# Style-modulated convolution chain followed by a LoRA feed-forward layer with residual

A Trainium2 kernel in raw Bass, and a series of changes to it. Each change is traced through the code, then its result is given.

The kernel handles 64 samples as eight octets of two halves, with five engine queues written by hand and ordered only by semaphores. A prologue computes styles, demodulation roots, blurred kernel strips, the LoRA-adjusted weights and the rows at the sequence ends. For each octet the tensor queue walks kernel taps backwards through the layers (`ps_av`, `ps_ay0`, `ps_h`), convolves the input with the resulting taps and applies the feed-forward matrix. The scalar and vector queues evacuate PSUM between those steps and split most operands into high and low parts, while GpSimd prepares strips and adds the bias rows. On the vector queue, `link` raises `ve` and waits for the new count, which orders one vector instruction after another.

## The inputs

The reference program's inputs, by name, type and shape:

~~~text
x: float32 [64, 32, 512]
cond_512: float32 [64, 64]
L0_cond_weights: float32 [4, 32, 32, 3]
L0_cond_biases: float32 [4, 32]
L0_cond_mod_w: float32 [4, 32, 64]
L0_cond_mod_b: float32 [4, 32]
L0_ffn_lora_A: float32 [8, 16, 512]
L0_ffn_lora_B: float32 [8, 512, 16]
L0_ffn_W: float32 [512, 512]
L0_ffn_bias: float32 [512]
L0_ffn_lora_weights: float32 [8]
~~~

## The kernel

This version passes the check below.

~~~python
from contextlib import ExitStack
import numpy as np
import concourse.bass as bass
from concourse import mybir
F32 = mybir.dt.float32
F32R = mybir.dt.float32r
ALU = mybir.AluOpType
ACT = mybir.ActivationFunctionType
B, C, L = 64, 32, 512
LAYERS, K, STYLE = 4, 3, 64
RANKS = 128
P = 128
POS = P // C
J = L // POS
OCT = 8
QUAD = 4
NOCT = B // OCT
HALVES = OCT // QUAD
TAPS = 6
SCALE = 1.0 / float(np.sqrt(C * K ** 2))
LORA_SCALE = 32 / 16
EPS = 1e-8
SPLIT = [(1, 0), (0, 1), (0, 0)]
BLUR = [1 / 8, 3 / 8, 3 / 8, 1 / 8]
W0T, W2T, W1F, W0F, W1T, W2F, W3F = range(7)
def build(nc, wpack, style, cols, lora_a, lora_b, wt, bias, x_blocks, x_edges, x_rows, out):
    ctx = ExitStack()
    with ctx:
        def sb(name, shape, dtype=F32):
            return ctx.enter_context(nc.sbuf_tensor(name, shape, dtype))
        def pair(name, shape):
            return [sb(f"{name}_hi", shape, F32R), sb(f"{name}_lo", shape, F32R)]
        def pb(name, shape):
            return ctx.enter_context(nc.psum_tensor(name, shape, F32))
        def sem(name):
            return ctx.enter_context(nc.semaphore(name))
        w_sb = sb("w_sb", [P, 7, K * C])
        style_sb = sb("style_sb", [STYLE, LAYERS * P + B])
        cols_sb = sb("cols_sb", [P, 9])
        lora_a_sb = sb("lora_a_sb", [P, J, POS])
        lora_b_sb = sb("lora_b_sb", [P, L])
        w_eff = sb("w_eff", [P, POS, L])
        bias_sb = sb("bias_sb", [P, L])
        x_edge = sb("x_edge", [P, 4, B])
        x_half = [sb(f"x_half{h}", [P, QUAD, J + 2]) for h in range(HALVES)]
        blur1 = sb("blur1", [P, TAPS * C])
        w1_blur = sb("w1_blur", [P, 2, K * C])
        blur1r = sb("blur1r", [P, TAPS * C])
        blur3r = sb("blur3r", [P, TAPS * C])
        s0t = sb("s0t", [P, 8 * C])
        s2t = sb("s2t", [P, 6 * C])
        s1t = sb("s1t", [P, 10 * C])
        s0t_pair = pair("s0t_pair", [P, 8 * C])
        s2t_pair = pair("s2t_pair", [P, 6 * C])
        s1t_pair = pair("s1t_pair", [P, 10 * C])
        s0f = sb("s0f", [P, 12 * C])
        s2f = sb("s2f", [P, 12 * C])
        s1f = sb("s1f", [P, 16 * C])
        s3f = sb("s3f", [P, 10 * C])
        w3_taps = sb("w3_taps", [P, 2, C])
        sty = sb("sty", [P, LAYERS, B])
        sty2 = sb("sty2", [P, LAYERS, B])
        root = sb("root", [P, LAYERS, B])
        root01 = sb("root01", [P, B])
        dem1 = sb("dem1", [P, B])
        dem2 = sb("dem2", [P, B])
        dem3 = sb("dem3", [P, B])
        eps_col = sb("eps_col", [P, 1])
        act_warm = sb("act_warm", [P, 1])
        wsq = sb("wsq", [C, LAYERS, K, POS, C])
        sc_t = sb("sc_t", [P, B])
        sc_v = sb("sc_v", [P, B])
        sc_y0 = sb("sc_y0", [P, B])
        bs_y0 = sb("bs_y0", [P, B])
        bs_v = sb("bs_v", [P, B])
        bs_t = sb("bs_t", [P, B])
        bs_end = sb("bs_end", [P, B])
        out_scale = sb("out_scale", [P, B // QUAD])
        out_const = sb("out_const", [P, B // QUAD])
        const_rep = sb("const_rep", [P, B])
        full_t = sb("full_t", [P, 2, OCT, C])
        full_v = sb("full_v", [P, 2, OCT, C])
        full_y0 = sb("full_y0", [P, 2, OCT, C])
        a_t = pair("a_t", [P, 2, OCT, C])
        a_v = pair("a_v", [P, 2, OCT, C])
        a_y0 = pair("a_y0", [P, 2, OCT, C])
        taps = sb("taps", [P, 3, POS, OCT, C])
        e_x = sb("e_x", [P, 4, B])
        e_y0 = sb("e_y0", [P, 7, B])
        e_v = sb("e_v", [P, 8, B])
        e_t = sb("e_t", [P, 8, B])
        e_const = sb("e_const", [P, B])
        e_diff = sb("e_diff", [P, 2, B])
        e_out = sb("e_out", [P, 2, P], F32R)
        ident = sb("ident", [P, P])
        y_half = [sb(f"y_half{h}", [P, 2, POS, QUAD, C], F32R) for h in range(HALVES)]
        w_pair = pair("w_pair", [P, POS, L])
        r_half = [sb(f"r_half{h}", [P, L]) for h in range(HALVES)]
        o_half = [sb(f"o_half{h}", [P, L]) for h in range(HALVES)]
        coef = sb("coef", [P, 1])
        lora_bc = sb("lora_bc", [P, L])
        w_part = sb("w_part", [P, 2, L])
        w_fold = sb("w_fold", [P, L])
        w_total = sb("w_total", [P, L])
        warm = sb("warm", [P, L], F32R)
        ones = sb("ones", [P, P])
        ps_y = [pb(f"ps_y{h}", [P, L]) for h in range(HALVES)]
        ps_z = [pb(f"ps_z{h}", [P, L]) for h in range(HALVES)]
        ps_av = pb("ps_av", [P, L])
        ps_ay0 = pb("ps_ay0", [P, L])
        ps_h = pb("ps_h", [P, L])
        ps_h4 = pb("ps_h4", [P, L])
        LORA_BANK = [ps_h, ps_h4, ps_y[1], ps_y[0]]
        e_dram = nc.dram_tensor("edge_rows", [2, 2 * POS, B, C], F32, kind="Internal").ap()
        ld_style = sem("ld_style")
        ld_cols = sem("ld_cols")
        ld_w = sem("ld_w")
        ld_xe = sem("ld_xe")
        ld_wt = sem("ld_wt")
        ld_lora_a = sem("ld_lora_a")
        ld_lora_b = sem("ld_lora_b")
        ld_bias = sem("ld_bias")
        ld_x = [sem(f"ld_x{h}") for h in range(HALVES)]
        ld_r = [sem(f"ld_r{h}") for h in range(HALVES)]
        zeroed = sem("zeroed")
        warm_ready = sem("warm_ready")
        taps_zeroed = sem("taps_zeroed")
        ident_zero = sem("ident_zero")
        ident_ready = sem("ident_ready")
        strip_t = sem("strip_t")
        strip_s1t = sem("strip_s1t")
        split_high = sem("split_high")
        split_low = sem("split_low")
        strip_f = sem("strip_f")
        ve = sem("ve")
        coef_ready = sem("coef_ready")
        sty_ready = sem("sty_ready")
        demod_in = sem("demod_in")
        squared = sem("squared")
        blur3_ready = sem("blur3_ready")
        w3_ready = sem("w3_ready")
        blur1_step = sem("blur1_step")
        blur1r_ready = sem("blur1r_ready")
        sty_mm = sem("sty_mm")
        dem_mm = sem("dem_mm")
        rooted = sem("rooted")
        lora_mm = sem("lora_mm")
        lora_added = sem("lora_added")
        w_high = sem("w_high")
        w_low = sem("w_low")
        w_parts = sem("w_parts")
        wfold_ready = sem("wfold_ready")
        wtot_mm = sem("wtot_mm")
        wtot_copied = sem("wtot_copied")
        e_in = sem("e_in")
        edge_mm = sem("edge_mm")
        e_stage = sem("e_stage")
        turned_mm = sem("turned_mm")
        lora_ready = sem("lora_ready")
        e_rows = sem("e_rows")
        edge_written = sem("edge_written")
        at_full = sem("at_full")
        at_high = sem("at_high")
        at_ready = sem("at_ready")
        av_mm = sem("av_mm")
        av_full = sem("av_full")
        av_high = sem("av_high")
        av_ready = sem("av_ready")
        ay0_mm = sem("ay0_mm")
        ay0_full = sem("ay0_full")
        ay0_high = sem("ay0_high")
        ay0_ready = sem("ay0_ready")
        h_mm = sem("h_mm")
        h_ready = sem("h_ready")
        taps_in = sem("taps_in")
        taps_moved = sem("taps_moved")
        conv_mm = [sem(f"conv_mm{h}") for h in range(HALVES)]
        y_high = [sem(f"y_high{h}") for h in range(HALVES)]
        y_low = [sem(f"y_low{h}") for h in range(HALVES)]
        ends_in = [sem(f"ends_in{h}") for h in range(HALVES)]
        z_mm = [sem(f"z_mm{h}") for h in range(HALVES)]
        r_biased = [sem(f"r_biased{h}") for h in range(HALVES)]
        r_const = [sem(f"r_const{h}") for h in range(HALVES)]
        o_ready = [sem(f"o_ready{h}") for h in range(HALVES)]
        stored = [sem(f"stored{h}") for h in range(HALVES)]
        block = ctx.enter_context(nc.Block())
        def window(strip, first, n=POS):
            return strip[:, first * C:(first + n) * C]
        def over_c(t, n=C):
            return t.unsqueeze(2).broadcast_to([P, OCT, n])
        def every_other(t, q, k0):
            return t[q, :].rearrange("c (k o) -> c k o", o=C)[:, k0:min(k0 + 5, TAPS):2, :]
        def repeated(kind):
            return w_sb[0:C, kind, :].rearrange("c (k o) -> c k o", o=C).unsqueeze(2).broadcast_to([C, K, POS, C])
        @block.sync
        def _(sp):
            sp.dma_start(style_sb[:, :], style).then_inc(ld_style, 16)
            sp.dma_start(w_sb[:, :, :].rearrange("p k f -> p (k f)"), wpack).then_inc(ld_w, 16)
            sp.dma_start(x_edge[:, :, :], x_edges).then_inc(ld_xe, 16)
            sp.dma_start(w_eff[:, :, :].rearrange("p q o -> p (q o)"), wt).then_inc(ld_wt, 16)
            sp.wait_ge(zeroed, 1)
            for h in range(HALVES):
                sp.dma_start(x_half[h][:, :, 1:1 + J], x_blocks[:, h * QUAD:(h + 1) * QUAD, :]).then_inc(ld_x[h], 16)
            for h in range(HALVES):
                sp.dma_start(r_half[h][:, :], x_rows[h * P:(h + 1) * P, :]).then_inc(ld_r[h], 16)
            def shift_taps(n):
                sp.wait_ge(h_ready, n + 1)
                sp.dma_start(taps[C:P, :, 1, :, :], taps[0:P - C, :, 0, :, :]).then_inc(taps_in, 16)
                sp.dma_start(taps[0:3 * C, 1:3, 3, :, :], taps[C:P, 0:2, 0, :, :]).then_inc(taps_in, 16)
            shift_taps(0)
            sp.wait_ge(e_rows, 1)
            for side in range(2):
                sp.dma_start(e_dram[side].rearrange("k b c -> b k c"),
                             e_out[side * B:(side + 1) * B, :, :].bitcast(F32)
                             .rearrange("b a (q c) -> b (a q) c", q=POS)).then_inc(edge_written, 16)
            def octet(i, last):
                for h in range(HALVES):
                    sp.wait_ge(y_low[h], i + 1)
                    sp.dma_start(y_half[h][0:P:P - 1, :, :, :, :].bitcast(F32).rearrange("s a q b c -> s (a q) (b c)"),
                                 e_dram[:, :, bass.ds(i * OCT + h * QUAD, QUAD), :].rearrange("s k b c -> s k (b c)")
                                 ).then_inc(ends_in[h], 16)
                    if not last:
                        sp.wait_ge(conv_mm[h], i + 1)
                        sp.dma_start(x_half[h][:, :, 1:1 + J],
                                     x_blocks[:, bass.ds((i + 1) * OCT + h * QUAD, QUAD), :]).then_inc(ld_x[h], 16)
                if not last:
                    shift_taps(i + 1)
                for h in range(HALVES):
                    sp.wait_ge(o_ready[h], i + 1)
                    sp.dma_start(out[bass.ds((i * HALVES + h) * P, P), :], o_half[h][:, :]).then_inc(stored[h], 16)
                    if not last:
                        sp.dma_start(r_half[h][:, :],
                                     x_rows[bass.ds(((i + 1) * HALVES + h) * P, P), :]).then_inc(ld_r[h], 16)
            sp.wait_ge(edge_written, 32)
            with sp.Fori(0, NOCT - 1) as i:
                octet(i, False)
            octet(NOCT - 1, True)
            for h in range(HALVES):
                sp.wait_ge(stored[h], 16 * NOCT)
        @block.gpsimd
        def _(pool):
            nc.gpsimd.memset(warm[:, :].bitcast(F32), 0.0).then_inc(warm_ready, 1)
            nc.gpsimd.memset(ones[:, :], 1.0)
            nc.gpsimd.memset(eps_col[:, :], EPS)
            for t in (blur3r, blur1r, blur1, s2t, s0t, s0f, s1t, s2f, s3f, s1f):
                nc.gpsimd.memset(t[:, :], 0.0)
            for h in range(HALVES):
                last = nc.gpsimd.memset(x_half[h][:, :, 0:J + 2:J + 1], 0.0)
            last.then_inc(zeroed, 1)
            strips = (s2t, s2t_pair), (s0t, s0t_pair), (s1t, s1t_pair)
            def low_strip(k):
                full, (high, low) = strips[k]
                pool.wait_ge(split_high, k + 1)
                nc.gpsimd.tensor_tensor(low[:, :], full[:, :], high[:, :].bitcast(F32),
                                        ALU.subtract).then_inc(split_low, 1)
                pool.wait_ge(split_low, k + 1)
            pool.wait_ge(zeroed, 1)
            pool.wait_ge(ld_w, 16)
            def place(strip, kind):
                for p in range(POS):
                    q = slice(p * C, (p + 1) * C)
                    nc.gpsimd.tensor_copy(strip[q, p * C:(p + K) * C], w_sb[q, kind, :]).then_inc(strip_t, 1)
            place(s2t, W2T)
            pool.wait_ge(strip_t, POS)
            pool.wait_ge(ld_xe, 16)
            pool.wait_ge(sty_ready, 1)
            nc.gpsimd.tensor_tensor(e_x[:, :, :], x_edge[:, :, :], sty[:, 0:1, :].broadcast_to([P, 4, B]),
                                    ALU.mult).then_inc(e_in, 1)
            pool.wait_ge(e_in, 1)
            place(s0t, W0T)
            pool.wait_ge(strip_t, 2 * POS)
            for k in range(2):
                nc.gpsimd.tensor_scalar(w1_blur[:, k, :], w_sb[:, W1F, :], 2.0 * BLUR[k], None,
                                        ALU.mult).then_inc(blur1_step, 1)
            pool.wait_ge(blur1_step, 2)
            for j in range(len(BLUR)):
                part = blur1[:, j * C:(j + K) * C]
                nc.gpsimd.tensor_tensor(part, part, w1_blur[:, 1 if j in (1, 2) else 0, :],
                                        ALU.add).then_inc(blur1_step, 1)
                pool.wait_ge(blur1_step, 3 + j)
            low_strip(0)
            low_strip(1)
            nc.gpsimd.memset(taps[:, 2, 0, :, :], 0.0)
            nc.gpsimd.memset(taps[:, 0, :, :, :], 0.0).then_inc(taps_zeroed, 1)
            pool.wait_ge(taps_zeroed, 1)
            low_strip(2)
            nc.gpsimd.memset(ident[:, :], 0.0).then_inc(ident_zero, 1)
            pool.wait_ge(ident_zero, 1)
            nc.gpsimd.affine_select(out=ident[:, :], in_=ident[:, :], compare_op=ALU.not_equal, fill=1.0, base=0,
                                    pattern=[[-1, P]], channel_multiplier=1).then_inc(ident_ready, 1)
            pool.wait_ge(ident_ready, 1)
            for q in range(POS):
                pool.wait_ge(w_high, q + 1)
                nc.gpsimd.tensor_tensor(w_pair[1][:, q, :], w_eff[:, q, :], w_pair[0][:, q, :].bitcast(F32),
                                        ALU.subtract).then_inc(w_low, 1)
                pool.wait_ge(w_low, q + 1)
            pool.wait_ge(lora_added, POS)
            for k in range(2):
                nc.gpsimd.tensor_tensor(w_part[:, k, :], w_eff[:, 2 * k, :], w_eff[:, 2 * k + 1, :],
                                        ALU.add).then_inc(w_parts, 1)
                pool.wait_ge(w_parts, k + 1)
            nc.gpsimd.tensor_tensor(w_fold[:, :], w_part[:, 0, :], w_part[:, 1, :], ALU.add).then_inc(wfold_ready, 1)
            pool.wait_ge(wfold_ready, 1)
            pool.wait_ge(ld_bias, 16)
            def octet(i):
                for h in range(HALVES):
                    pool.wait_ge(ld_r[h], 16 * (i + 1))
                    nc.gpsimd.tensor_tensor(r_half[h][:, :], r_half[h][:, :], bias_sb[:, :],
                                            ALU.add).then_inc(r_biased[h], 1)
                    pool.wait_ge(r_biased[h], i + 1)
            with pool.Fori(0, NOCT) as i:
                octet(i)
        @block.scalar
        def _(act):
            act.dma_start(cols_sb[:, :], cols).then_inc(ld_cols, 16)
            act.dma_start(lora_b_sb[:, :], lora_b).then_inc(ld_lora_b, 16)
            act.dma_start(lora_a_sb[:, :, :].rearrange("r j q -> r (j q)"), lora_a).then_inc(ld_lora_a, 16)
            act.dma_start(bias_sb[:, :], bias.broadcast_to([P, L])).then_inc(ld_bias, 16)
            act.wait_ge(zeroed, 1)
            nc.scalar.activation(act_warm[:, :], eps_col[:, :], ACT.Sqrt)
            act.wait_ge(ld_cols, 16)
            nc.scalar.mul(coef[:, :], cols_sb[:, 8:9], LORA_SCALE).then_inc(coef_ready, 1)
            act.wait_ge(coef_ready, 1)
            act.wait_ge(ld_lora_b, 16)
            nc.scalar.activation(lora_bc[:, :], lora_b_sb[:, :], ACT.Copy, scale=coef[:, 0:1]).then_inc(lora_ready, 1)
            def place(strip, at, src, n):
                for p in range(POS):
                    q = slice(p * C, (p + 1) * C)
                    nc.scalar.activation(strip[q, at(p) * C:(at(p) + n) * C].rearrange("c (k o) -> c k o", o=C),
                                         src(p, q), ACT.Copy).then_inc(strip_f, 1)
            def shift_taps(n):
                act.wait_ge(h_ready, n + 1)
                for q, rows, src, blocks in ((2, slice(64, P), slice(0, 64), slice(0, 3)),
                                             (2, slice(0, 64), slice(64, P), slice(1, 3)),
                                             (3, slice(96, P), slice(0, 32), slice(0, 3)),
                                             (1, slice(0, 32), slice(96, P), slice(1, 3))):
                    before = slice(blocks.start - 1, blocks.stop - 1) if blocks.start else blocks
                    nc.scalar.activation(taps[rows, blocks, q, :, :].rearrange("p g b c -> p g (b c)"),
                                         taps[src, before, 0, :, :].rearrange("p g b c -> p g (b c)"),
                                         ACT.Copy).then_inc(taps_moved, 1)
            def high(full, parts, full_sem, high_sem, n):
                act.wait_ge(full_sem, n + 1)
                nc.scalar.activation(parts[0][:, :, :, :], full[:, :, :, :], ACT.Copy).then_inc(high_sem, 1)
            def high_w(q):
                act.wait_ge(lora_added, q + 1)
                nc.scalar.activation(w_pair[0][:, q, :], w_eff[:, q, :], ACT.Copy).then_inc(w_high, 1)
            act.wait_ge(ld_w, 16)
            place(s0f, lambda p: p + 3, lambda p, q: w_sb[q, W0F, :].rearrange("c (k o) -> c k o", o=C), K)
            act.wait_ge(dem_mm, 1)
            nc.scalar.activation(root[:, 2, :], ps_av[:, 2 * B:3 * B], ACT.Sqrt, bias=eps_col[:, :]).then_inc(rooted, 1)
            act.wait_ge(blur3_ready, 1)
            for p in range(POS):
                q = slice(p * C, (p + 1) * C)
                nc.scalar.activation(w3_taps[q, :, :],
                                     blur3r[q, :].rearrange("c (k o) -> c k o", o=C)[:, 3 - p:6 - p:2, :],
                                     ACT.Copy).then_inc(w3_ready, 1)
            for l, kind in ((3, W3F), (0, W0F), (1, W1T)):
                nc.scalar.activation(wsq[:, l, :, :, :], repeated(kind), ACT.Square).then_inc(squared, 1)
            act.wait_ge(dem_mm, 2)
            nc.scalar.activation(root[:, 0:2, :].rearrange("p l b -> p (l b)"), ps_z[1][:, 0:2 * B],
                                 ACT.Sqrt, bias=eps_col[:, :])
            nc.scalar.activation(root[:, 3, :], ps_z[1][:, 3 * B:4 * B], ACT.Sqrt,
                                 bias=eps_col[:, :]).then_inc(rooted, 1)
            act.wait_ge(blur1r_ready, 1)
            for p in range(POS):
                q = slice(p * C, (p + 1) * C)
                first = {0: -2, 1: -1, 2: -1, 3: 0}[p]
                nc.scalar.activation(s1t[q, (first + 4) * C:(first + 7) * C].rearrange("c (k o) -> c k o", o=C),
                                     every_other(blur1r, q, 4 - p + 2 * first), ACT.Copy).then_inc(strip_s1t, 1)
            act.wait_ge(blur1_step, 2 + len(BLUR))
            place(s1f, lambda p: 2 * p + 2, lambda p, q: blur1[q, :].rearrange("c (k o) -> c k o", o=C), TAPS)
            act.wait_ge(strip_t, POS)
            nc.scalar.activation(s2t_pair[0][:, :], s2t[:, :], ACT.Copy).then_inc(split_high, 1)
            place(s2f, lambda p: p + 3, lambda p, q: w_sb[q, W2F, :].rearrange("c (k o) -> c k o", o=C), K)
            act.wait_ge(strip_t, 2 * POS)
            nc.scalar.activation(s0t_pair[0][:, :], s0t[:, :], ACT.Copy).then_inc(split_high, 1)
            act.wait_ge(strip_s1t, POS)
            nc.scalar.activation(s1t_pair[0][:, :], s1t[:, :], ACT.Copy).then_inc(split_high, 1)
            place(s3f, lambda p: p // 2 + 3, lambda p, q: every_other(blur3r, q, 3 - p + 2 * (p // 2 - 1)), 3)
            high_w(0)
            high_w(1)
            high_w(2)
            shift_taps(0)
            high(full_t, a_t, at_full, at_high, 1)
            high_w(3)
            high(full_v, a_v, av_full, av_high, 1)
            def octet(i, walk=True, start=True):
                first = isinstance(i, int) and i == 0
                for h in range(HALVES):
                    if h == 0 and walk and not first:
                        high(full_v, a_v, av_full, av_high, i + 1)
                    act.wait_ge(conv_mm[h], i + 1)
                    if not first:
                        act.wait_ge(z_mm[h], i)
                    nc.scalar.activation(y_half[h][:, 0, :, :, :].rearrange("j q b c -> j b q c"),
                                         ps_y[h][:, :].rearrange("j (b q c) -> j b q c", b=QUAD, q=POS),
                                         ACT.Copy).then_inc(y_high[h], 1)
                    if h == 0 and walk:
                        high(full_y0, a_y0, ay0_full, ay0_high, i + 1)
                if walk:
                    shift_taps(i + 1)
                if start:
                    high(full_t, a_t, at_full, at_high, i + 2)
            octet(0)
            with act.Fori(1, NOCT - 2) as i:
                octet(i)
            octet(NOCT - 2, start=False)
            octet(NOCT - 1, walk=False, start=False)
        @block.vector
        def _(dve):
            done = [0]
            def link(ins):
                done[0] += 1
                ins.then_inc(ve, 1)
                dve.wait_ge(ve, done[0])
            V = nc.vector
            dve.wait_ge(ld_w, 16)
            w2 = repeated(W2F)
            V.tensor_tensor(wsq[:, 2, :, :, :], w2, w2, ALU.mult).then_inc(demod_in, 1)
            dve.wait_ge(sty_mm, 1)
            dve.wait_ge(ld_cols, 16)
            for l in range(LAYERS):
                last = V.tensor_scalar(sty[:, l, :], ps_z[0][:, l * B:(l + 1) * B], cols_sb[:, l:l + 1], SCALE,
                                       ALU.add, ALU.mult)
            last.then_inc(sty_ready, 1)
            dve.wait_ge(sty_ready, 1)
            V.tensor_tensor(sty2[:, :, :], sty[:, :, :], sty[:, :, :], ALU.mult).then_inc(demod_in, 1)
            def blur(j, *kernels, signal=None):
                for dst, kind, gain in kernels:
                    part = dst[:, j * C:(j + K) * C]
                    last = V.scalar_tensor_tensor(part, w_sb[:, kind, :], gain * BLUR[j], part, ALU.mult, ALU.add)
                if signal is None:
                    link(last)
                else:
                    last.then_inc(signal, 1)
            dve.wait_ge(zeroed, 1)
            blur(0, (blur3r, W3F, 1.0))
            V.tensor_scalar(bs_end[:, :], sty[:, 2, :], cols_sb[:, 5:6], -2.0 * BLUR[0], ALU.mult, ALU.mult)
            blur(1, (blur3r, W3F, 1.0))
            V.tensor_scalar(bs_v[:, :], sty[:, 2, :], cols_sb[:, 5:6], 2.0, ALU.mult, ALU.mult)
            blur(2, (blur3r, W3F, 1.0))
            V.tensor_scalar(bs_t[:, :], sty[:, 3, :], cols_sb[:, 6:7], None, ALU.mult)
            blur(3, (blur3r, W3F, 1.0), signal=blur3_ready)
            V.tensor_tensor(sc_v[:, :], sty[:, 2, :], sty[:, 1, :], ALU.mult)
            dve.wait_ge(rooted, 1)
            link(V.reciprocal(dem2[:, :], root[:, 2, :]))
            link(V.tensor_tensor(sc_t[:, :], sty[:, 3, :], dem2[:, :], ALU.mult))
            def start_taps(col):
                for slot in range(2):
                    last = V.tensor_tensor(full_t[:, slot, :, :],
                                           w3_taps[:, slot, :].unsqueeze(1).broadcast_to([P, OCT, C]),
                                           over_c(sc_t[:, col]), ALU.mult)
                last.then_inc(at_full, 1)
            def low(full, parts, high_sem, ready, n):
                dve.wait_ge(high_sem, n)
                V.tensor_tensor(parts[1][:, :, :, :], full[:, :, :, :], parts[0][:, :, :, :].bitcast(F32),
                                ALU.subtract).then_inc(ready, 1)
            dve.wait_ge(w3_ready, POS)
            start_taps(slice(0, OCT))
            blur(0, (blur1r, W1T, 2.0))
            dve.wait_ge(rooted, 2)
            V.tensor_tensor(root01[:, :], root[:, 0, :], root[:, 1, :], ALU.mult)
            blur(1, (blur1r, W1T, 2.0))
            blur(2, (blur1r, W1T, 2.0))
            blur(3, (blur1r, W1T, 2.0), signal=blur1r_ready)
            def scale_av(col):
                V.tensor_tensor(full_v[:, :, :, :], ps_av[:, :].rearrange("p (s b c) -> p s b c", s=2, b=OCT),
                                sc_v[:, col].unsqueeze(1).unsqueeze(3).broadcast_to([P, 2, OCT, C]),
                                ALU.mult).then_inc(av_full, 1)
            def scale_ay0(col):
                V.tensor_tensor(full_y0[:, :, :, :], ps_ay0[:, :].rearrange("p (s b c) -> p s b c", s=2, b=OCT),
                                sc_y0[:, col].unsqueeze(1).unsqueeze(3).broadcast_to([P, 2, OCT, C]),
                                ALU.mult).then_inc(ay0_full, 1)
            def scale_h(col):
                V.tensor_tensor(taps[:, 0:2, 0, :, :], ps_h[:, :].rearrange("p (s b c) -> p s b c", s=2, b=OCT),
                                sty[:, 0, col].unsqueeze(1).unsqueeze(3).broadcast_to([P, 2, OCT, C]), ALU.mult)
                V.tensor_tensor(taps[0:C, 2, 0, :, :], ps_h4[0:C, 0:OCT * C].rearrange("p (b c) -> p b c", b=OCT),
                                sty[0:C, 0, col].unsqueeze(2).broadcast_to([C, OCT, C]),
                                ALU.mult).then_inc(h_ready, 1)
            def add_lora(q):
                dve.wait_ge(lora_mm, q + 1)
                dve.wait_ge(ld_wt, 16)
                V.tensor_tensor(w_eff[:, q, :], w_eff[:, q, :], LORA_BANK[q][:, :], ALU.add).then_inc(lora_added, 1)
            dve.wait_ge(av_mm, 1)
            scale_av(slice(0, OCT))
            V.reciprocal(dem1[:, :], root[:, 1, :])
            link(V.reciprocal(sc_y0[:, :], root01[:, :]))
            link(V.tensor_scalar(bs_y0[:, :], dem1[:, :], cols_sb[:, 4:5], None, ALU.mult))
            V.tensor_copy(e_y0[:, 0:7:3, :], bs_y0[:, :].unsqueeze(1).broadcast_to([P, 3, B]))
            dve.wait_ge(edge_mm, 1)
            two = [P, 2, B]
            y0_left, y0_right = e_y0[:, 2:6:3, :], e_y0[:, 1:5:3, :]
            for k, dst in ((0, y0_left), (1, y0_right)):
                last = V.tensor_tensor(dst, ps_y[0][:, 2 * k * B:2 * (k + 1) * B].rearrange("p (k b) -> p k b", b=B),
                                       sc_y0[:, :].unsqueeze(1).broadcast_to(two), ALU.mult)
            link(last)
            for dst in (y0_left, y0_right):
                last = V.tensor_tensor(dst, dst, bs_y0[:, :].unsqueeze(1).broadcast_to(two), ALU.add)
            last.then_inc(e_stage, 1)
            add_lora(0)
            dve.wait_ge(ay0_mm, 1)
            scale_ay0(slice(0, OCT))
            add_lora(1)
            add_lora(2)
            def end_stage(dst, src, scale, shift):
                eight = [P, 8, B]
                link(V.tensor_tensor(dst[:, :, :], src[:, :].rearrange("p (k b) -> p k b", b=B),
                                     scale[:, :].unsqueeze(1).broadcast_to(eight), ALU.mult))
                return V.tensor_tensor(dst[:, :, :], dst[:, :, :], shift[:, :].unsqueeze(1).broadcast_to(eight),
                                       ALU.add)
            dve.wait_ge(edge_mm, 2)
            link(end_stage(e_v, ps_z[0], sc_v, bs_v))
            V.tensor_tensor(e_v[0:C, 0, :], e_v[0:C, 0, :], bs_end[0:C, :], ALU.add)
            V.tensor_tensor(e_v[P - C:P, 7, :], e_v[P - C:P, 7, :], bs_end[P - C:P, :],
                            ALU.add).then_inc(e_stage, 1)
            dve.wait_ge(h_mm, 1)
            dve.wait_ge(taps_zeroed, 1)
            scale_h(slice(0, OCT))
            start_taps(slice(OCT, 2 * OCT))
            add_lora(3)
            dve.wait_ge(edge_mm, 3)
            end_stage(e_t, ps_z[1], sc_t, bs_t).then_inc(e_stage, 1)
            low(full_t, a_t, at_high, at_ready, 1)
            V.reciprocal(dem3[:, :], root[:, 3, :])
            dve.wait_ge(edge_mm, 4)
            link(V.tensor_copy(e_const[:, :], ps_z[0][:, B:2 * B]))
            V.tensor_tensor(e_diff[:, :, :], ps_z[0][:, 0:3 * B].rearrange("p (k b) -> p k b", b=B)[:, 0:3:2, :],
                            e_const[:, :].unsqueeze(1).broadcast_to(two), ALU.subtract).then_inc(e_stage, 1)
            link(V.tensor_tensor(const_rep[:, :], e_const[:, :], dem3[:, :], ALU.mult))
            dve.wait_ge(av_mm, 2)
            scale_av(slice(OCT, 2 * OCT))
            low(full_v, a_v, av_high, av_ready, 1)
            dve.wait_ge(turned_mm, 1)
            link(V.tensor_copy(e_out[:, 0, :], ps_z[1][:, 0:P]))
            V.tensor_tensor(e_out[:, 1, :], ps_z[1][:, 0:P], e_out[:, 0, :].bitcast(F32),
                            ALU.subtract).then_inc(e_rows, 1)
            for r in range(QUAD):
                q = slice(r * C, (r + 1) * C)
                V.tensor_copy(out_scale[q, :], dem3[q, r:B:QUAD])
                last = V.tensor_scalar(out_const[q, :], const_rep[q, r:B:QUAD], cols_sb[q, 7:8], None, ALU.add)
            link(last)
            def copy_w_total():
                dve.wait_ge(wtot_mm, 1)
                V.tensor_copy(w_total[:, :], ps_z[0][:, :]).then_inc(wtot_copied, 1)
                dve.wait_ge(wtot_copied, 1)
            def octet(i, walk=True, start=True):
                def col(n):
                    return slice(n * OCT, (n + 1) * OCT) if isinstance(n, int) else bass.ds(n * OCT, OCT)
                def row(t, h):
                    return t[:, bass.ds(i * HALVES + h, 1)]
                def add_const(h):
                    dve.wait_ge(r_biased[h], i + 1)
                    V.scalar_tensor_tensor(r_half[h][:, :], w_total[:, :], row(out_const, h), r_half[h][:, :],
                                           ALU.mult, ALU.add).then_inc(r_const[h], 1)
                def y_low_part(h):
                    dve.wait_ge(y_high[h], i + 1)
                    V.tensor_tensor(y_half[h][:, 1, :, :, :].rearrange("j q b c -> j b q c"),
                                    ps_y[h][:, :].rearrange("j (b q c) -> j b q c", b=QUAD, q=POS),
                                    y_half[h][:, 0, :, :, :].bitcast(F32).rearrange("j q b c -> j b q c"),
                                    ALU.subtract).then_inc(y_low[h], 1)
                first = isinstance(i, int) and i == 0
                if walk and not first:
                    dve.wait_ge(av_mm, i + 2)
                    scale_av(col(i + 1))
                    low(full_v, a_v, av_high, av_ready, i + 1)
                y_low_part(0)
                if walk:
                    dve.wait_ge(ay0_mm, i + 2)
                    scale_ay0(col(i + 1))
                    low(full_y0, a_y0, ay0_high, ay0_ready, i + 1)
                y_low_part(1)
                if first:
                    copy_w_total()
                if walk:
                    dve.wait_ge(h_mm, i + 2)
                    scale_h(col(i + 1))
                if start:
                    start_taps(col(i + 2))
                for h in range(HALVES):
                    add_const(h)
                for h in range(HALVES):
                    dve.wait_ge(z_mm[h], i + 1)
                    dve.wait_ge(r_const[h], i + 1)
                    if not (isinstance(i, int) and i == 0):
                        dve.wait_ge(stored[h], 16 * i)
                    V.scalar_tensor_tensor(o_half[h][:, :], ps_z[h][:, :], row(out_scale, h), r_half[h][:, :],
                                           ALU.mult, ALU.add).then_inc(o_ready[h], 1)
                    if start and h == 0:
                        low(full_t, a_t, at_high, at_ready, i + 2)
            octet(0)
            with dve.Fori(1, NOCT - 2) as i:
                octet(i)
            octet(NOCT - 2, start=False)
            octet(NOCT - 1, walk=False, start=False)
        @block.tensor
        def _(pe):
            mm = nc.tensor.matmul
            def keep_warm(n):
                for _ in range(n):
                    mm(ps_ay0[:, :], warm[:, 0:P], warm[:, :], start=True, stop=True)
            pe.wait_ge(warm_ready, 1)
            keep_warm(5)
            pe.wait_ge(ld_style, 16)
            for l in range(LAYERS):
                last = mm(ps_z[0][:, l * B:(l + 1) * B], style_sb[:, l * P:(l + 1) * P],
                          style_sb[:, LAYERS * P:], start=True, stop=True)
            last.then_inc(sty_mm, 1)
            def lora(q):
                mm(LORA_BANK[q][:, :], lora_a_sb[:, :, q], lora_bc[:, :],
                   start=True, stop=True).then_inc(lora_mm, 1)
            keep_warm(7)
            pe.wait_ge(demod_in, 2)
            def sum_squares(dst, l):
                for k in range(K):
                    last = mm(dst[:, l * B:(l + 1) * B], wsq[:, l, k, :, :].rearrange("i r o -> i (r o)"),
                              sty2[0:C, l, :], start=(k == 0), stop=(k == K - 1))
                return last
            sum_squares(ps_av, 2).then_inc(dem_mm, 1)
            pe.wait_ge(lora_ready, 1)
            pe.wait_ge(ld_lora_a, 16)
            lora(0)
            def walk(dst, *terms):
                passes = [(strip[pw], first, state[pm], slot) for strip, first, state, slot in terms
                          for pw, pm in (SPLIT if len(strip) == 2 else [(0, 0)])]
                for k, (strip, first, state, slot) in enumerate(passes):
                    last = mm(dst, window(strip, first), state[:, slot, :, :].rearrange("p b c -> p (b c)"),
                              start=(k == 0), stop=(k == len(passes) - 1))
                return last
            one, two = slice(0, OCT * C), slice(OCT * C, 2 * OCT * C)
            def walk_t_to_v(s2t_pair=s2t_pair, a_t=a_t):
                walk(ps_av[:, one], (s2t_pair, 0, a_t, 1))
                walk(ps_av[:, two], (s2t_pair, 2, a_t, 0)).then_inc(av_mm, 1)
            def walk_v_to_y0(s1t_pair=s1t_pair, a_v=a_v):
                walk(ps_ay0[:, one], (s1t_pair, 2, a_v, 0), (s1t_pair, 0, a_v, 1))
                walk(ps_ay0[:, two], (s1t_pair, 6, a_v, 0), (s1t_pair, 4, a_v, 1)).then_inc(ay0_mm, 1)
            def walk_y0_to_x(s0t_pair=s0t_pair, a_y0=a_y0):
                walk(ps_h4[:, one], (s0t_pair, 4, a_y0, 1))
                walk(ps_h[:, one], (s0t_pair, 0, a_y0, 0))
                walk(ps_h[:, two], (s0t_pair, 4, a_y0, 0), (s0t_pair, 0, a_y0, 1)).then_inc(h_mm, 1)
            def accumulate(*terms):
                for k, (dst, w, m) in enumerate(terms):
                    last = mm(dst, w, m, start=(k == 0), stop=(k == len(terms) - 1))
                return last
            def blocks(t, first, n, step=1):
                return t[:, first:first + (n - 1) * step + 1:step, :]
            def banked(ps, first, n, step=1):
                return blocks(ps[:, :].rearrange("p (k b) -> p k b", b=B), first, n, step)
            pe.wait_ge(strip_t, POS)
            pe.wait_ge(at_full, 1)
            walk_t_to_v([s2t], [full_t])
            for n, l in enumerate((3, 0, 1)):
                pe.wait_ge(squared, n + 1)
                last = sum_squares(ps_z[1], l)
            last.then_inc(dem_mm, 1)
            pe.wait_ge(strip_f, POS)
            pe.wait_ge(e_in, 1)
            p0 = ps_y[0]
            accumulate((banked(p0, 0, 4), window(s0f, 4), blocks(e_x, 0, 4)),
                       (banked(p0, 0, 2, 2), window(s0f, 0), blocks(e_x, 1, 2, 2)),
                       (banked(p0, 1, 2, 2), window(s0f, 8), blocks(e_x, 0, 2, 2))).then_inc(edge_mm, 1)
            lora(1)
            pe.wait_ge(av_full, 1)
            pe.wait_ge(strip_s1t, POS)
            walk_v_to_y0([s1t], [full_v])
            pe.wait_ge(e_stage, 1)
            pe.wait_ge(strip_f, 2 * POS)
            p1 = ps_z[0]
            accumulate((banked(p1, 0, 4), window(s1f, 4), blocks(e_y0, 2, 4)),
                       (banked(p1, 1, 3), window(s1f, 12), blocks(e_y0, 0, 3)))
            accumulate((banked(p1, 4, 4), window(s1f, 8), blocks(e_y0, 1, 4)),
                       (banked(p1, 4, 3), window(s1f, 0), blocks(e_y0, 4, 3))).then_inc(edge_mm, 1)
            lora(2)
            pe.wait_ge(ay0_full, 1)
            pe.wait_ge(lora_added, 2)
            walk_y0_to_x([s0t], [full_y0])
            pe.wait_ge(e_stage, 2)
            pe.wait_ge(strip_f, 3 * POS)
            p2 = ps_z[1]
            accumulate((banked(p2, 0, 8), window(s2f, 4), blocks(e_v, 0, 8)),
                       (banked(p2, 0, 3), window(s2f, 0), blocks(e_v, 5, 3)),
                       (banked(p2, 5, 3), window(s2f, 8), blocks(e_v, 0, 3)),
                       (banked(p2, 4, 2), window(s2f, 0), blocks(e_v, 2, 2)),
                       (banked(p2, 2, 2), window(s2f, 8), blocks(e_v, 4, 2)),
                       (banked(p2, 6, 1), window(s2f, 0), blocks(e_v, 1, 1)),
                       (banked(p2, 1, 1), window(s2f, 8), blocks(e_v, 6, 1)),
                       ).then_inc(edge_mm, 1)
            lora(3)
            pe.wait_ge(e_stage, 3)
            pe.wait_ge(strip_f, 4 * POS)
            accumulate(
                       (banked(p1, 0, 3), window(s3f, 4), blocks(e_t, 0, 3)),
                       (banked(p1, 0, 3), window(s3f, 2), blocks(e_t, 5, 3)),
                       (banked(p1, 0, 1), window(s3f, 0), blocks(e_t, 3, 1)),
                       (banked(p1, 1, 1), window(s3f, 0), blocks(e_t, 1, 1)),
                       (banked(p1, 2, 1), window(s3f, 6), blocks(e_t, 4, 1)),
                       (banked(p1, 1, 1), window(s3f, 6), blocks(e_t, 6, 1)),
                       ).then_inc(edge_mm, 1)
            pe.wait_ge(split_low, 3)
            pe.wait_ge(at_ready, 1)
            walk_t_to_v()
            def turn_ends():
                pe.wait_ge(e_stage, 4)
                pe.wait_ge(ident_ready, 1)
                nc.tensor.transpose(ps_z[1][:, 0:P], e_diff[:, :, :].rearrange("p s b -> p (s b)"),
                                    ident[:, :]).then_inc(turned_mm, 1)
            def sum_w():
                pe.wait_ge(wfold_ready, 1)
                mm(ps_z[0][:, :], ones[:, :], w_fold[:, :], start=True, stop=True).then_inc(wtot_mm, 1)
            def convolve(h):
                for b in range(QUAD):
                    s = h * QUAD + b
                    for g in range(3):
                        last = mm(ps_y[h][:, b * P:(b + 1) * P], x_half[h][:, b, g:g + J],
                                  taps[:, g, :, s, :], start=(g == 0), stop=(g == 2))
                last.then_inc(conv_mm[h], 1)
            def feed_forward(h):
                for q in range(POS):
                    for k, (py, pw) in enumerate(SPLIT):
                        last = mm(ps_z[h][:, :], y_half[h][:, py, q, :, :].rearrange("j b c -> j (b c)"),
                                  w_pair[pw][:, q, :], start=(q == 0 and k == 0), stop=(q == POS - 1 and k == 2))
                last.then_inc(z_mm[h], 1)
            def octet(i, last_octet):
                first_octet = isinstance(i, int) and i == 0
                if not last_octet and not first_octet:
                    pe.wait_ge(at_ready, i + 1)
                    walk_t_to_v()
                pe.wait_ge(ld_x[0], 16 * (i + 1))
                pe.wait_ge(taps_in, 32 * (i + 1))
                pe.wait_ge(taps_moved, 4 * (i + 1))
                if first_octet:
                    pe.wait_ge(lora_added, POS)
                convolve(0)
                if first_octet:
                    turn_ends()
                if not last_octet:
                    pe.wait_ge(av_ready, i + 1)
                    walk_v_to_y0()
                pe.wait_ge(ld_x[1], 16 * (i + 1))
                convolve(1)
                if first_octet:
                    sum_w()
                if not last_octet:
                    pe.wait_ge(ay0_ready, i + 1)
                    walk_y0_to_x()
                for h in range(HALVES):
                    pe.wait_ge(ends_in[h], 16 * (i + 1))
                    if first_octet and h == 0:
                        pe.wait_ge(w_low, POS)
                        pe.wait_ge(wtot_copied, 1)
                    if not first_octet:
                        pe.wait_ge(o_ready[h], i)
                    feed_forward(h)
            octet(0, False)
            with pe.Fori(1, NOCT - 1) as i:
                octet(i, False)
            octet(NOCT - 1, True)
_OUT = (B, C, L)
def kernel(**inputs):
    import concourse.bacc as bacc
    from concourse.bass_utils import run_bass_kernel_spmd
    a = {k: np.asarray(v) for k, v in inputs.items()}
    w = a["L0_cond_weights"]
    rev = w[:, :, :, ::-1]
    kinds = [w[0].transpose(0, 2, 1), w[2].transpose(0, 2, 1), w[1].transpose(0, 2, 1),
             rev[0].transpose(1, 2, 0), rev[1].transpose(1, 2, 0), rev[2].transpose(1, 2, 0),
             rev[3].transpose(1, 2, 0)]
    wpack = np.tile(np.stack(kinds, 1).reshape(C, 7 * K * C), (POS, 1))
    mod = a["L0_cond_mod_w"].transpose(2, 0, 1)
    mod = np.broadcast_to(mod[:, :, None, :], (STYLE, LAYERS, POS, C)).reshape(STYLE, LAYERS * P)
    style = np.concatenate([mod, a["cond_512"].T], 1)
    lw = np.broadcast_to(a["L0_ffn_lora_weights"][:, None], (8, 16)).reshape(P, 1)
    cols = np.concatenate([np.tile(a["L0_cond_mod_b"].T, (POS, 1)), np.tile(a["L0_cond_biases"].T, (POS, 1)), lw], 1)
    x = a["x"]
    blocks = x.reshape(B, C, J, POS).transpose(3, 1, 0, 2).reshape(P, B, J)
    arrays = {
        "wpack": wpack, "style": style, "cols": cols,
        "lora_a": a["L0_ffn_lora_A"].reshape(RANKS, L),
        "lora_b": a["L0_ffn_lora_B"].transpose(0, 2, 1).reshape(RANKS, L),
        "wt": a["L0_ffn_W"].T.reshape(P, POS * L),
        "bias": a["L0_ffn_bias"].reshape(1, L),
        "x_blocks": blocks,
        "x_edges": blocks[:, :, [0, 1, J - 2, J - 1]].transpose(0, 2, 1),
        "x_rows": x.reshape(B * C, L),
    }
    arrays = {k: np.ascontiguousarray(v) for k, v in arrays.items()}
    nc = bacc.Bacc("TRN2", target_bir_lowering=False, num_devices=1)
    args = [nc.dram_tensor(k, v.shape, F32, kind="ExternalInput").ap() for k, v in arrays.items()]
    res = nc.dram_tensor("out", (B * C, L), F32, kind="ExternalOutput").ap()
    build(nc, *args, res)
    r = run_bass_kernel_spmd(nc, [arrays], core_ids=[0])
    return r.results[0]["out"].reshape(_OUT)
~~~

## The check

Each version is built for the chip and then run in the instruction-level simulator with its race detector on. The run must end, and the outputs must be finite and agree with the reference within bounds. A version can fail by a data race (a PSUM bank conflict among them), a semaphore race, a deadlock, NaN or inf, wrong values, a read of memory that it has not written, or a refusal by the build. The simulator fills memory that was never written with NaN and refuses most reads of bytes that still belong to an earlier tile.

## Change 1, to the kernel above

~~~diff
--- before.py
+++ after.py
@@ -102,7 +102,7 @@
         w_part = sb("w_part", [P, 2, L])
         w_fold = sb("w_fold", [P, L])
         w_total = sb("w_total", [P, L])
-        warm = sb("warm", [P, L], F32R)
+        warm = sb("warm", [P, 2 * P], F32R)
         ones = sb("ones", [P, P])
         ps_y = [pb(f"ps_y{h}", [P, L]) for h in range(HALVES)]
         ps_z = [pb(f"ps_z{h}", [P, L]) for h in range(HALVES)]
@@ -319,6 +319,11 @@
             act.wait_ge(zeroed, 1)
             nc.scalar.activation(act_warm[:, :], eps_col[:, :], ACT.Sqrt)
             act.wait_ge(ld_cols, 16)
+            act.wait_ge(ld_w, 16)
+            def square(l, kind):
+                nc.scalar.activation(wsq[:, l, :, :, :], repeated(kind), ACT.Square).then_inc(squared, 1)
+            square(3, W3F)
+            square(0, W0F)
             nc.scalar.mul(coef[:, :], cols_sb[:, 8:9], LORA_SCALE).then_inc(coef_ready, 1)
             act.wait_ge(coef_ready, 1)
             act.wait_ge(ld_lora_b, 16)
@@ -344,8 +349,6 @@
             def high_w(q):
                 act.wait_ge(lora_added, q + 1)
                 nc.scalar.activation(w_pair[0][:, q, :], w_eff[:, q, :], ACT.Copy).then_inc(w_high, 1)
-            act.wait_ge(ld_w, 16)
-            place(s0f, lambda p: p + 3, lambda p, q: w_sb[q, W0F, :].rearrange("c (k o) -> c k o", o=C), K)
             act.wait_ge(dem_mm, 1)
             nc.scalar.activation(root[:, 2, :], ps_av[:, 2 * B:3 * B], ACT.Sqrt, bias=eps_col[:, :]).then_inc(rooted, 1)
             act.wait_ge(blur3_ready, 1)
@@ -354,8 +357,8 @@
                 nc.scalar.activation(w3_taps[q, :, :],
                                      blur3r[q, :].rearrange("c (k o) -> c k o", o=C)[:, 3 - p:6 - p:2, :],
                                      ACT.Copy).then_inc(w3_ready, 1)
-            for l, kind in ((3, W3F), (0, W0F), (1, W1T)):
-                nc.scalar.activation(wsq[:, l, :, :, :], repeated(kind), ACT.Square).then_inc(squared, 1)
+            square(1, W1T)
+            place(s0f, lambda p: p + 3, lambda p, q: w_sb[q, W0F, :].rearrange("c (k o) -> c k o", o=C), K)
             act.wait_ge(dem_mm, 2)
             nc.scalar.activation(root[:, 0:2, :].rearrange("p l b -> p (l b)"), ps_z[1][:, 0:2 * B],
                                  ACT.Sqrt, bias=eps_col[:, :])
@@ -483,6 +486,8 @@
                 V.tensor_tensor(w_eff[:, q, :], w_eff[:, q, :], LORA_BANK[q][:, :], ALU.add).then_inc(lora_added, 1)
             dve.wait_ge(av_mm, 1)
             scale_av(slice(0, OCT))
+            dve.wait_ge(rooted, 2)
+            link(V.tensor_tensor(root01[:, :], root[:, 0, :], root[:, 1, :], ALU.mult))
             V.reciprocal(dem1[:, :], root[:, 1, :])
             link(V.reciprocal(sc_y0[:, :], root01[:, :]))
             link(V.tensor_scalar(bs_y0[:, :], dem1[:, :], cols_sb[:, 4:5], None, ALU.mult))
@@ -517,10 +522,10 @@
             dve.wait_ge(taps_zeroed, 1)
             scale_h(slice(0, OCT))
             start_taps(slice(OCT, 2 * OCT))
-            add_lora(3)
             dve.wait_ge(edge_mm, 3)
             end_stage(e_t, ps_z[1], sc_t, bs_t).then_inc(e_stage, 1)
             low(full_t, a_t, at_high, at_ready, 1)
+            add_lora(3)
             V.reciprocal(dem3[:, :], root[:, 3, :])
             dve.wait_ge(edge_mm, 4)
             link(V.tensor_copy(e_const[:, :], ps_z[0][:, B:2 * B]))
@@ -597,9 +602,9 @@
             mm = nc.tensor.matmul
             def keep_warm(n):
                 for _ in range(n):
-                    mm(ps_ay0[:, :], warm[:, 0:P], warm[:, :], start=True, stop=True)
+                    mm(ps_ay0[:, 0:2 * P], warm[:, 0:P], warm[:, :], start=True, stop=True)
             pe.wait_ge(warm_ready, 1)
-            keep_warm(5)
+            keep_warm(17)
             pe.wait_ge(ld_style, 16)
             for l in range(LAYERS):
                 last = mm(ps_z[0][:, l * B:(l + 1) * B], style_sb[:, l * P:(l + 1) * P],
@@ -608,7 +613,7 @@
             def lora(q):
                 mm(LORA_BANK[q][:, :], lora_a_sb[:, :, q], lora_bc[:, :],
                    start=True, stop=True).then_inc(lora_mm, 1)
-            keep_warm(7)
+            keep_warm(10)
             pe.wait_ge(demod_in, 2)
             def sum_squares(dst, l):
                 for k in range(K):
@@ -619,6 +624,9 @@
             pe.wait_ge(lora_ready, 1)
             pe.wait_ge(ld_lora_a, 16)
             lora(0)
+            pe.wait_ge(squared, 2)
+            for l in (3, 0):
+                sum_squares(ps_z[1], l)
             def walk(dst, *terms):
                 passes = [(strip[pw], first, state[pm], slot) for strip, first, state, slot in terms
                           for pw, pm in (SPLIT if len(strip) == 2 else [(0, 0)])]
@@ -648,10 +656,8 @@
             pe.wait_ge(strip_t, POS)
             pe.wait_ge(at_full, 1)
             walk_t_to_v([s2t], [full_t])
-            for n, l in enumerate((3, 0, 1)):
-                pe.wait_ge(squared, n + 1)
-                last = sum_squares(ps_z[1], l)
-            last.then_inc(dem_mm, 1)
+            pe.wait_ge(squared, 3)
+            sum_squares(ps_z[1], 1).then_inc(dem_mm, 1)
             pe.wait_ge(strip_f, POS)
             pe.wait_ge(e_in, 1)
             p0 = ps_y[0]
~~~

The change shrinks `warm` and its matmuls while adding more of them, moves two squares, two `sum_squares` calls, the `s0f` placement and `add_lora(3)`, and computes `root01` a second time. Two things are to be checked: whether each `squared` count awaited on the tensor queue covers the `wsq` layers then read, and whether `low(full_t, ...)` can run before `add_lora(3)` without a circular wait.

On the scalar queue `act.wait_ge(ld_w, 16)` now stands before `square(3, W3F)` and `square(0, W0F)`, and `square(1, W1T)` follows the `w3_taps` copies. Each raises `squared` by one, nothing else does, and ScalarE's queue is strict FIFO. A count of 2 therefore means layers 3 and 0, and 3 adds layer 1. The tensor queue awaits 2 before `for l in (3, 0):` and 3 before `sum_squares(ps_z[1], 1)`, so each count covers the layers read.

`low(full_t, a_t, at_high, at_ready, 1)` awaits `at_high` at 1. The scalar queue raises it ahead of `high_w(3)`, the first scalar line to need `lora_added` at 4. The lines before it need `lora_added` 3, `h_ready` 1 and `at_full` 2, all issued earlier on the vector queue. `edge_mm` 3 precedes `lora(3)` on the tensor queue. No wait leads back to `add_lora(3)`.

The second `root01` product is linked before its reader, and the 256 columns of `warm` match `ps_ay0[:, 0:2 * P]`.

Verdict: it passes the check.

Result: the version passed the check.

## Change 2, on top of change 1

~~~diff
--- before.py
+++ after.py
@@ -461,8 +461,6 @@
             dve.wait_ge(w3_ready, POS)
             start_taps(slice(0, OCT))
             blur(0, (blur1r, W1T, 2.0))
-            dve.wait_ge(rooted, 2)
-            V.tensor_tensor(root01[:, :], root[:, 0, :], root[:, 1, :], ALU.mult)
             blur(1, (blur1r, W1T, 2.0))
             blur(2, (blur1r, W1T, 2.0))
             blur(3, (blur1r, W1T, 2.0), signal=blur1r_ready)
@@ -613,7 +611,7 @@
             def lora(q):
                 mm(LORA_BANK[q][:, :], lora_a_sb[:, :, q], lora_bc[:, :],
                    start=True, stop=True).then_inc(lora_mm, 1)
-            keep_warm(10)
+            keep_warm(7)
             pe.wait_ge(demod_in, 2)
             def sum_squares(dst, l):
                 for k in range(K):
~~~

The change deletes the earlier `rooted` wait and `root01` product from among the `blur1r` steps, leaving the later pair, and lowers the second `keep_warm` count to 7. Two things are to be checked: whether everything the vector queue reads from `root` comes after a wait for `rooted` at 2, and whether `root01` is complete before the reciprocal into `sc_y0` reads it.

The scalar queue writes `root[:, 2, :]` and raises `rooted` to 1, then writes `root[:, 0:2, :]` and `root[:, 3, :]`, the last raising it to 2. ScalarE's queue is strict FIFO, so 2 covers all four layers. On the vector queue `dem2` reads layer 2 after the wait for 1, which is all that layer needs. The other readers are the `root01` product, `dem1` and `dem3`, and the kept `dve.wait_ge(rooted, 2)` stands before all three. The `blur1r` steps and `scale_av` read nothing of `root`.

The kept product is wrapped in `link`, the ninth such call: three in the `blur3r` steps, `dem2`, `sc_t`, and three in the `blur1r` steps come first. The queue waits for `ve` at 9 before it goes on to `V.reciprocal(dem1[:, :], root[:, 1, :])` and the `sc_y0` reciprocal, so `root01` is complete when read.

The matmuls in `keep_warm(7)` raise no semaphore. `walk_v_to_y0` later overwrites what they leave in `ps_ay0`.

Verdict: it passes the check.

Result: the version passed the check.

## Change 3, on top of change 2

~~~diff
--- before.py
+++ after.py
@@ -102,7 +102,7 @@
         w_part = sb("w_part", [P, 2, L])
         w_fold = sb("w_fold", [P, L])
         w_total = sb("w_total", [P, L])
-        warm = sb("warm", [P, 2 * P], F32R)
+        warm = sb("warm", [P, L], F32R)
         ones = sb("ones", [P, P])
         ps_y = [pb(f"ps_y{h}", [P, L]) for h in range(HALVES)]
         ps_z = [pb(f"ps_z{h}", [P, L]) for h in range(HALVES)]
@@ -611,7 +611,7 @@
             def lora(q):
                 mm(LORA_BANK[q][:, :], lora_a_sb[:, :, q], lora_bc[:, :],
                    start=True, stop=True).then_inc(lora_mm, 1)
-            keep_warm(7)
+            keep_warm(10)
             pe.wait_ge(demod_in, 2)
             def sum_squares(dst, l):
                 for k in range(K):
~~~

The change widens `warm` back to `[P, L]` and raises the second `keep_warm` count to 10, leaving the matmul inside `keep_warm` as it stands. Two things are to be checked: whether the moving operand `warm[:, :]` has the column count of the output `ps_ay0[:, 0:2 * P]`, and whether the warm-up writes to `ps_ay0` precede `walk_v_to_y0` without disturbing its result.

`warm` is now `[P, L]`, which is 128 by 512. The matmul in `keep_warm` still reads `mm(ps_ay0[:, 0:2 * P], warm[:, 0:P], warm[:, :], start=True, stop=True)`. Its stationary operand has 128 columns, which fits the 128 output partitions. Its moving operand `warm[:, :]` has 512 columns, while the output slice has 2 × 128 = 256. A matmul produces one output column for each moving column, so 512 columns are asked to go into 256. The shapes are fixed while the kernel is built, and the first call met is `keep_warm(17)`, ahead of the call whose count the diff raises. The build stops there.

The warm-up matmuls stand on the tensor queue before `walk_v_to_y0`, and matmuls complete in program order. The walk's two halves write columns 0 to 255 and 256 to 511 with `start=True` on the first matmul of each, so nothing of the warm-up would remain in `ps_ay0`. That place is in order, but the kernel never gets as far as running it.

Verdict: the build refuses it.

Result: the version was refused by the build.

~~~text
AssertionError: matmul output free dimension mismatch: expected 512 (rhs free dimension), but got 256
  line 793, in kernel: build(nc, *args, res)
  line 598, in build: @block.tensor
  line 605, in _: keep_warm(17)
  line 603, in keep_warm: mm(ps_ay0[:, 0:2 * P], warm[:, 0:P], warm[:, :], start=True, stop=True)
~~~

## Change 4, on top of change 1

~~~diff
--- before.py
+++ after.py
@@ -461,8 +461,6 @@
             dve.wait_ge(w3_ready, POS)
             start_taps(slice(0, OCT))
             blur(0, (blur1r, W1T, 2.0))
-            dve.wait_ge(rooted, 2)
-            V.tensor_tensor(root01[:, :], root[:, 0, :], root[:, 1, :], ALU.mult)
             blur(1, (blur1r, W1T, 2.0))
             blur(2, (blur1r, W1T, 2.0))
             blur(3, (blur1r, W1T, 2.0), signal=blur1r_ready)
~~~

The change deletes the earlier wait on `rooted` and the earlier product into `root01` from among the `blur1r` steps, so only the later, linked product remains. Two things are to be checked: whether every vector read of `root` layers 0, 1 and 3 follows a wait for `rooted` at 2, and whether `blur1r_ready` still signals a complete `blur1r`.

After `scale_av(slice(0, OCT))` the vector queue still holds `dve.wait_ge(rooted, 2)`, followed by the linked product of layers 0 and 1, `dem1` from layer 1 and, much later, `dem3` from layer 3. The scalar queue raises `rooted` to 2 with the write of `root[:, 3, :]`, issued behind `root[:, 0:2, :]` in a strict FIFO queue. These reads all follow that wait. The scalar activations that raise it stand ahead of `act.wait_ge(blur1r_ready, 1)`, so the two queues do not wait on each other in a circle. The linked product awaits `ve` at 9 before the `sc_y0` reciprocal.

Each `blur1r` step adds into three of the six taps, starting at tap `j`, and neighbouring steps share two taps. Steps 0, 1 and 2 go through `link`, awaiting `ve` at 6, 7 and 8, so every step sees the finished sums of the one before. The deleted lines stood after step 0's wait and wrote nothing in `blur1r`. Step 3 carries `signal=blur1r_ready`, and its completion means all four contributions are in place.

Verdict: it passes the check.

Result: the version passed the check.

## Change 5, on top of change 4

~~~diff
--- before.py
+++ after.py
@@ -485,7 +485,7 @@
             dve.wait_ge(av_mm, 1)
             scale_av(slice(0, OCT))
             dve.wait_ge(rooted, 2)
-            link(V.tensor_tensor(root01[:, :], root[:, 0, :], root[:, 1, :], ALU.mult))
+            V.tensor_tensor(root01[:, :], root[:, 0, :], root[:, 1, :], ALU.mult)
             V.reciprocal(dem1[:, :], root[:, 1, :])
             link(V.reciprocal(sc_y0[:, :], root01[:, :]))
             link(V.tensor_scalar(bs_y0[:, :], dem1[:, :], cols_sb[:, 4:5], None, ALU.mult))
~~~

The change removes the `link` around the one remaining product into `root01`, so that instruction no longer increments `ve` or is waited on. Two things are to be checked: whether the reciprocal into `sc_y0` reads `root01` only after that product has completed, and whether the `ve` counts awaited by later `link` calls still match the increments issued.

The product into `root01` now carries no increment, and the version it starts from holds no other write of `root01`. Before it the queue waits for `av_mm` 1 and `rooted` 2, and its last `ve` wait is for 8, after the third `blur1r` step. After it comes `V.reciprocal(dem1[:, :], root[:, 1, :])`, then the reciprocal into `sc_y0`, which reads `root01`. No wait stands between the write and that read, and the `link` around the reader waits only afterwards.

The Trainium skill, page "VectorE: DVE Perf Modes", states that the drain does not make a same-engine read after write safe. It also reports that one intervening Vector instruction, here `dem1`, removed the staleness measured, so a chip may not show it. The check's race detector still finds the read of `root01` unordered after its write.

`link` adds to `done[0]` and attaches the `ve` increment in one call, so removing it takes away both. The `sc_y0` call becomes the ninth and awaits 9 against nine increments. The counts match; the race remains.

Verdict: it fails with a data race.

Result: the version failed with a data race.

~~~text
RaceCondition: Single-core race (core 0)
READ(root01) without proper synchronization with prior op WRITE(root01) which is DVE instruction #24, but this READ is only synchronized with DVE instructions through #21.
Prior Instruction I-439 : DVE TensorTensor wait:S[rooted]>=2 out=[dt.float32@root01_set:[[64, 128], [1, 64]]] in=[dt.float32@root_set:[[256, 128], [1, 64]], dt.float32@root_set+64:[[256, 128], [1, 64]]] op=AluOpType.mult 
Current Instruction I-441 : DVE Reciprocal out=[dt.float32@sc_y0_set:[[64, 128], [1, 64]]] in=[dt.float32@root01_set:[[64, 128], [1, 64]]]  update:S[ve]++1
~~~

## Change 6, on top of change 4

~~~diff
--- before.py
+++ after.py
@@ -622,9 +622,6 @@
             pe.wait_ge(lora_ready, 1)
             pe.wait_ge(ld_lora_a, 16)
             lora(0)
-            pe.wait_ge(squared, 2)
-            for l in (3, 0):
-                sum_squares(ps_z[1], l)
             def walk(dst, *terms):
                 passes = [(strip[pw], first, state[pm], slot) for strip, first, state, slot in terms
                           for pw, pm in (SPLIT if len(strip) == 2 else [(0, 0)])]
@@ -654,8 +651,10 @@
             pe.wait_ge(strip_t, POS)
             pe.wait_ge(at_full, 1)
             walk_t_to_v([s2t], [full_t])
-            pe.wait_ge(squared, 3)
-            sum_squares(ps_z[1], 1).then_inc(dem_mm, 1)
+            for n, l in enumerate((3, 0, 1)):
+                pe.wait_ge(squared, n + 1)
+                last = sum_squares(ps_z[1], l)
+            last.then_inc(dem_mm, 1)
             pe.wait_ge(strip_f, POS)
             pe.wait_ge(e_in, 1)
             p0 = ps_y[0]
~~~

The change moves the `sum_squares` calls for layers 3 and 0 back behind the first `walk_t_to_v`, in one loop with layer 1 that waits on `squared` before each. Two things are to be checked: whether the scalar queue raises `squared` in the layer order 3, 0, 1, and whether `dem_mm` reaches 2 only once all three sums are in `ps_z[1]`.

The scalar queue issues `square(3, W3F)`, `square(0, W0F)` and, after the `w3_taps` copies, `square(1, W1T)`, each raising `squared` by one on a strict FIFO engine. The loop takes layers in the order 3, 0, 1 and awaits 1, 2 and 3, so each sum reads a finished layer of `wsq`. `square(1, W1T)` itself sits behind waits for `dem_mm` 1 and `blur3_ready` 1. The tensor queue raises `dem_mm` to 1 before the loop, and the vector queue's `blur3r` steps do not need the loop, so no circle forms.

`dem_mm` has two increments: one on `sum_squares(ps_av, 2)` and one on `last`, the third matmul of layer 1. Matmuls complete in program order, so at 2 all nine matmuls of the loop are done. Each layer owns its 64 columns of `ps_z[1]` and finishes its three-matmul group before the next `start=True`, which clears the bank's written-bits and leaves finished data alone. The scalar queue reads columns 0 to 127 and 192 to 255 only after the wait for 2.

Verdict: it passes the check.

Result: the version passed the check.
